# A change to a kernel

A Trainium2 kernel in raw Bass. Each change is traced through the code before it is run; then its result is given, and at the end why.

## The inputs

From the reference program:

~~~python
kernel_name = 'mk_macaron_d1_jaxref_r8_dc1da6'
~~~

The reference program's inputs, by name, type and shape:

~~~text
L0_attn_x: float32 [16, 256, 128]
L0_attn_Wq: float32 [128, 1024]
L0_attn_Wk: float32 [128, 1024]
L0_attn_Wv: float32 [128, 1024]
L0_attn_Wo: float32 [1024, 128]
L0_ffn_Wr: float32 [128, 8]
L0_ffn_br: float32 [8]
L0_ffn_W1: float32 [8, 128, 512]
L0_ffn_b1: float32 [8, 512]
L0_ffn_W2: float32 [8, 512, 128]
L0_ffn_b2: float32 [8, 128]
~~~

## The kernel

This version passes the check below. Parts that the changes do not touch are left out, as marked.

~~~python
from contextlib import ExitStack
import concourse.bass as bass
from concourse import mybir
F32 = mybir.dt.float32
F32R = mybir.dt.float32r
I32 = mybir.dt.int32
U32 = mybir.dt.uint32
ALU = mybir.AluOpType
ACT = mybir.ActivationFunctionType
AX = mybir.AxisListType
P = 128
BATCH, SEQ, D = 16, 256, 128
HEADS, HEAD = 16, 64
EXPERTS, DFF = 8, 512
TILES = BATCH * SEQ // P
QT = SEQ // P
PARTS = 2
PT = TILES // PARTS
NGP = PT + EXPERTS
NG = PARTS * NGP
FC = DFF // P
HALF = HEADS // 2
PAIRS = HALF // 2
EPS = 1e-5
ROW = 4
RING = 4
C_ID, C_LOW, C_ONE = 0, P, 2 * P
C_ROPE = 3 * P
C_DESC = C_ROPE + 4 * QT * HEAD
C_THR = C_DESC + EXPERTS
C_TIX = C_THR + PT
C_ALL = C_TIX + NGP
# ... lines 33 to 59 left out
def macaron_kernel(nc, x, wq, wk, wv, wo, wr, br, w1, b1, w2, b2, consts, out):
    x_t = x.rearrange("b (n p) d -> p (b n) d", p=P)
    out_t = out.rearrange("b (n p) d -> p (b n) d", p=P)
    grouped_x = [nc.dram_tensor(f"grouped_x{k}", [NGP * P, D], F32).ap() for k in range(PARTS)]
    grouped_y = [nc.dram_tensor(f"grouped_y{k}", [NGP * P, D], F32).ap() for k in range(PARTS)]
    with ExitStack() as ctx:
        def sb(name, shape, dt=F32):
            return ctx.enter_context(nc.sbuf_tensor(name, shape, dt))
        def sem(name):
            return ctx.enter_context(nc.semaphore(name))
        bank = [ctx.enter_context(nc.psum_tensor(f"bank{n}", [P, 512], F32)) for n in range(8)]
        con = sb("con", [P, C_ALL])
        X = sb("X", [P, TILES, D])
        XN = sb("XN", [P, TILES, D])
# ... lines 74 to 81 left out
        ones = sb("ones", [P, PT * EXPERTS])
# ... lines 83 to 86 left out
        stats = sb("stats", [P, TILES, 6])
        mv = sb("mv", [P, TILES, 2])
        ln = sb("ln", [P, 6, TILES])
        rstd = ln[:, 5, :]
        XNT = sb("XNT", [P, 2, ROW * P])
        R = sb("R", [P, 8, TILES * EXPERTS])
# ... lines 93 to 96 left out
        place = sb("place", [P, TILES], U32)
        half_gate = sb("half_gate", [P, TILES])
        XG = sb("XG", [P, RING, D])
        XT = sb("XT", [P, 2, P])
        shared = sb("shared", [P, 4 * DFF])
        Hs = shared[:, 0:2 * DFF].rearrange("p (r f) -> p r f", r=2)
        HT = shared[:, 2 * DFF:4 * DFF].rearrange("p (r c t) -> p r c t", r=2, c=FC)
        Y = sb("Y", [P, RING, D])
# ... lines 105 to 112 left out
        V = sb("V", [P, 2, QT, 512])
# ... lines 114 to 116 left out
        E = sb("E", [P, 4, QT, SEQ])
        ET = sb("ET", [P, 2, QT * SEQ])
        OT = shared[:, :].rearrange("p (j s) -> p j s", j=HEADS // 2)
# ... lines 120 to 122 left out
        def table(kind, which, tt):
            at = C_ROPE + ((2 * kind + which) * QT + tt) * HEAD
            return con[:, at:at + HEAD]
# ... lines 126 to 136 left out
        dve_step = sem("dve_step")
        out_done = sem("out_done")
        steps = [0]
        def link(eng, ins):
            ins.then_inc(dve_step, 1)
            steps[0] += 1
            eng.wait_ge(dve_step, steps[0])
        class Sems:
            pass
        def ffn_sems(n):
            s = Sems()
            s.var_ready = sem(f"f{n}_var_ready")
            s.sqrt_ready = sem(f"f{n}_sqrt_ready")
            s.normed = sem(f"f{n}_normed")
            s.turned = sem(f"f{n}_turned")
            s.turned_out = sem(f"f{n}_turned_out")
            s.logits = sem(f"f{n}_logits")
            s.shifted = sem(f"f{n}_shifted")
            s.exped = sem(f"f{n}_exped")
            s.onehot = sem(f"f{n}_onehot")
            s.ranked = sem(f"f{n}_ranked")
            s.routed = sem(f"f{n}_routed")
            s.scattered = [sem(f"f{n}_scattered{k}") for k in range(PARTS)]
            s.xg_in = [sem(f"f{n}_xg_in{r}") for r in range(RING)]
            s.xt_mm = sem(f"f{n}_xt_mm")
            s.xt_out = sem(f"f{n}_xt_out")
            s.h_mm = sem(f"f{n}_h_mm")
            s.h_out = sem(f"f{n}_h_out")
# ... lines 165 to 168 left out
            s.y_stored = [sem(f"f{n}_y_stored{r}") for r in range(RING)]
            s.gathered = [sem(f"f{n}_gathered{r}") for r in range(TILES // ROW)]
            s.added = sem(f"f{n}_added")
            s.measured = sem(f"f{n}_measured")
            return s
        ffn = [ffn_sems(0), ffn_sems(1)]
        ln2_var = sem("ln2_var")
        ln2_sqrt = sem("ln2_sqrt")
# ... lines 177 to 197 left out
        wo_added = sem("wo_added")
        attn_done = wo_added
        block = ctx.enter_context(nc.Block())
        def ffn_load_store(sp, s):
            def load(part, j, r, free):
                if free is not None:
                    sp.wait_ge(s.xt_mm, free)
                sp.dma_start(XG[:, r, :], grouped_x[part][bass.ds((j - part * NGP) * P, P), :]).then_inc(s.xg_in[r], 16)
            def store(part, j, r):
                sp.wait_ge(s.y_out, j + 1)
                sp.dma_start(grouped_y[part][bass.ds((j - part * NGP) * P, P), :], Y[:, r, :]).then_inc(s.y_stored[r], 16)
            behind = 2 * RING
            for part in range(PARTS):
# ... lines 211 to 226 left out
        def ffn_tensor(pe, s, n):
            for part in range(PARTS):
# ... lines 229 to 245 left out
                pe.matmul(bank[3][:, cols], lower, R[:, 3, cols], start=True, stop=True)
                pe.matmul(bank[4][:, cols], ones_sq, R[:, 3, cols], start=True, stop=True).then_inc(s.ranked, 1)
            def turn_x(j, r, q):
                pe.wait_ge(s.xg_in[r], (q + 1) * 16)
                if not (isinstance(j, int) and j == 0):
                    pe.wait_ge(s.xt_out, j)
                pe.transpose(bank[0][:, 0:P], XG[:, r, :], ident).then_inc(s.xt_mm, 1)
            experts = [pe.alloc_register(f"f{n}_expert{r}") for r in range(RING)]
            def load_expert(q, r):
                pe.reg_load(experts[r % RING], expert_of[0:1, bass.ds(q * RING + r, 1)])
            def expert(r):
                return pe.snap(experts[r % RING], min_val=0, max_val=EXPERTS - 1)
            def slot(q, r, w1=True, th=True, tx=True, w2=True, ahead=True):
                j, p = q * RING + r, r % 2
                if w1:
                    e = expert(r)
                    pe.wait_ge(s.xt_out, j + 1)
                    if not (isinstance(j, int) and j < 2):
                        pe.wait_ge(s.h_out, j - 1)
                    pe.matmul(bank[1 + p][:, :], XT[:, p, :], W1[:, bass.ds(e * DFF, DFF)],
                              start=True, stop=True).then_inc(s.h_mm, 1)
                    if ahead:
                        load_expert(q, r + 1)
                if th:
                    pe.wait_ge(s.h_out, j)
                    if not (isinstance(j, int) and j < 3):
                        pe.wait_ge(s.ht_out, j - 2)
                    for c in range(FC):
                        mm = pe.transpose(bank[3 + (1 - p)][:, c * P:(c + 1) * P],
                                          Hs[:, 1 - p, c * P:(c + 1) * P], ident)
                    mm.then_inc(s.ht_mm, 1)
                if tx:
                    turn_x(j + 2, (r + 2) % RING, q + (r + 2) // RING)
                if w2:
                    e2 = expert(r - 2)
                    pe.wait_ge(s.ht_out, j - 1)
                    if not (isinstance(j, int) and j < 4):
                        pe.wait_ge(s.y_out, j - 3)
                    for c in range(FC):
                        mm = pe.matmul(bank[5 + p][:, 0:D], HT[:, p, c, :],
                                       W2[:, bass.ds(e2 * (FC * D) + c * D, D)],
                                       start=(c == 0), stop=(c == FC - 1))
                    mm.then_inc(s.y_mm, 1)
            pe.wait_ge(s.routed, PARTS)
            if n == 0:
                pe.wait_ge(ffn_w_in, 32)
# ... lines 292 to 299 left out
            for r in range(RING):
                slot(NG // RING - 1, r, tx=r < 2, ahead=r < RING - 1)
            slot(NG // RING, 0, w1=False, tx=False)
            slot(NG // RING, 1, w1=False, th=False, tx=False)
        def logits(pe, s, g):
            pe.wait_ge(s.turned_out, g + 1)
            for k in range(ROW):
                t = g * ROW + k
                mm = pe.matmul(bank[2][:, t * EXPERTS:(t + 1) * EXPERTS], XNT[:, g % 2, k * P:(k + 1) * P],
                               Wr[:, :], start=True, stop=True)
            mm.then_inc(s.logits, 1)
        def of_part(part):
            return slice(part * PT, (part + 1) * PT)
        def act_sqrt(act, part, var_ready, count, sqrt_ready):
            act.wait_ge(var_ready, count)
            act.activation(ln[:, 1, of_part(part)], ln[:, 0, of_part(part)], ACT.Sqrt).then_inc(sqrt_ready, 1)
        def ffn_scalar(act, s):
            for part in range(PARTS):
                act_sqrt(act, part, s.var_ready, part + 1, s.sqrt_ready)
                for g in range(part * PT // ROW, (part + 1) * PT // ROW):
                    act.wait_ge(s.turned, g + 1)
                    if g >= 2:
                        act.wait_ge(s.logits, g - 1)
                    act.activation(XNT[:, g % 2, :], bank[g % 2][:, :], ACT.Copy).then_inc(s.turned_out, 1)
                cols = slice(part * PT * EXPERTS, (part + 1) * PT * EXPERTS)
                act.wait_ge(s.shifted, part + 1)
                act.activation(R[:, 4, cols], R[:, 1, cols], ACT.Exp).then_inc(s.exped, 1)
            def copy_x(j, p):
                act.wait_ge(s.xt_mm, j + 1)
                if not (isinstance(j, int) and j < 2):
                    act.wait_ge(s.h_mm, j - 1)
                act.activation(XT[:, p, :], bank[0][:, 0:P], ACT.Copy).then_inc(s.xt_out, 1)
            def slot(j, p, xt=True):
                act.wait_ge(s.h_mm, j + 1)
                if not (isinstance(j, int) and j < 2):
                    act.wait_ge(s.ht_mm, j - 1)
                act.activation(Hs[:, p, :], bank[1 + p][:, :], ACT.Copy).then_inc(s.h_out, 1)
                if xt:
                    copy_x(j + 2, p)
            copy_x(0, 0)
            copy_x(1, 1)
            slot(0, 0)
            slot(1, 1)
            with act.Fori(1, NG // 2 - 1) as q:
                for p in range(2):
                    slot(q * 2 + p, p)
            slot(NG - 2, 0, xt=False)
            slot(NG - 1, 1, xt=False)
        def norm_stats(dve, part, s_var, s_sqrt, count):
            for t in range(part * PT, (part + 1) * PT):
                ins = dve.bn_aggr(mv[:, t, :], stats[:, t, :])
            link(dve, ins)
            sl = of_part(part)
            link(dve, dve.tensor_scalar(ln[:, 0, sl], mv[:, sl, 1], EPS, None, ALU.add))
            dve.drain().then_inc(s_var, 1)
            dve.wait_ge(s_sqrt, count)
            link(dve, dve.reciprocal(ln[:, 2, sl], ln[:, 1, sl]))
            link(dve, dve.tensor_tensor(ln[:, 3, sl], ln[:, 0, sl], ln[:, 2, sl], ALU.mult))
            link(dve, dve.tensor_tensor(ln[:, 4, sl], ln[:, 1, sl], ln[:, 3, sl], ALU.add))
            link(dve, dve.tensor_scalar(ln[:, 3, sl], ln[:, 4, sl], 0.5, None, ALU.mult))
            link(dve, dve.reciprocal(rstd[:, sl], ln[:, 3, sl]))
        def row_stats(dve, n, part):
            for t in range(part * PT, (part + 1) * PT):
                if n == 0 and t % 8 == 0:
                    dve.wait_ge(x_in[t // 8], 16)
                ins = dve.bn_stats(stats[:, t, :], X[:, t, :])
            link(dve, ins)
        def normalise(dve, s, part):
            norm_stats(dve, part, s.var_ready, s.sqrt_ready, part + 1)
            for t in range(part * PT, (part + 1) * PT):
                dve.tensor_scalar(XN[:, t, :], X[:, t, :], mv[:, t, 0:1], rstd[:, t:t + 1],
                                  ALU.subtract, ALU.mult).then_inc(s.normed, 1)
        def ffn_vector(dve, s, n):
            row_stats(dve, n, 0)
            normalise(dve, s, 0)
            row_stats(dve, n, 1)
            for part in range(PARTS):
                if part == 1:
                    normalise(dve, s, part)
                route(dve, s, n, part)
            multiply(dve, s, n)
        def route(dve, s, n, part):
            if n == 0 and part == 0:
                dve.wait_ge(b1_turned, 1)
                dve.tensor_copy(b1_col[:, :], bank[5][:, 0:EXPERTS * FC]).then_inc(b1_set, 1)
                dve.wait_ge(b1_set, 1)
                dve.wait_ge(con_in, 16)
                dve.wait_ge(small_in, 16 * 4)
            def te(ap):
                return ap.rearrange("p (t e) -> p t e", e=EXPERTS)
            def et(ap):
                return ap.rearrange("p (e t) -> p e t", t=PT)
            def by_tile(v):
                return v.unsqueeze(2).to_broadcast([P, PT, EXPERTS])
            full = [P, PT, EXPERTS]
            desc = con[:, C_DESC:C_DESC + EXPERTS].unsqueeze(1).to_broadcast(full)
            sl = of_part(part)
            cols = slice(part * PT * EXPERTS, (part + 1) * PT * EXPERTS)
            lg, sh, cand, oh, ex, cnt, inc, exc = (R[:, k, cols] for k in range(8))
            mx, cm, se = (small[:, k, sl] for k in range(3))
            n_of, n_tiles, upto, before, adj = (small[:, k, part * PT:part * PT + EXPERTS] for k in range(3, 8))
            place_f, gate = small[:, 8, sl], small[:, 9, sl]
            dve.wait_ge(s.logits, (part + 1) * PT // ROW)
            link(dve, dve.tensor_tensor(te(lg), te(bank[2][:, cols]),
                                        br_all[:, :].unsqueeze(1).to_broadcast(full), ALU.add))
            link(dve, dve.tensor_reduce(mx, te(lg), AX.X, ALU.max))
            dve.tensor_tensor(te(sh), te(lg), by_tile(mx), ALU.subtract).then_inc(s.shifted, 1)
            link(dve, dve.tensor_tensor(te(cand), te(lg), by_tile(mx), ALU.is_equal))
            link(dve, dve.tensor_tensor(te(cand), te(cand), desc, ALU.mult))
            link(dve, dve.tensor_reduce(cm, te(cand), AX.X, ALU.max))
            dve.tensor_tensor(te(oh), te(cand), by_tile(cm), ALU.is_equal).then_inc(s.onehot, 1)
            dve.wait_ge(s.exped, part + 1)
            link(dve, dve.tensor_reduce(se, te(ex), AX.X, ALU.add))
            link(dve, dve.reciprocal(gate, se))
            link(dve, dve.tensor_scalar(half_gate[:, sl], gate, 0.5, None, ALU.mult))
            dve.wait_ge(s.ranked, part + 1)
            link(dve, dve.tensor_copy(et(cnt), te(bank[4][:, cols]).rearrange("p t e -> p e t")))
            dve.wait_ge(const_set, 2)
            link(dve, dve.tensor_tensor_scan(inc, ones[:, :], cnt, 0.0, ALU.mult, ALU.add))
            link(dve, dve.tensor_tensor(exc, inc, cnt, ALU.subtract))
            link(dve, dve.tensor_reduce(n_of, et(cnt), AX.X, ALU.add))
            thr = con[:, C_THR:C_THR + PT].unsqueeze(1).to_broadcast([P, EXPERTS, PT])
            link(dve, dve.tensor_tensor(et(sh), n_of.unsqueeze(2).to_broadcast([P, EXPERTS, PT]), thr, ALU.is_gt))
            link(dve, dve.tensor_reduce(n_tiles, et(sh), AX.X, ALU.add))
            link(dve, dve.tensor_tensor_scan(upto, ones[:, 0:EXPERTS], n_tiles, 0.0, ALU.mult, ALU.add))
            link(dve, dve.tensor_tensor(before, upto, n_tiles, ALU.subtract))
            link(dve, dve.scalar_tensor_tensor(out=adj, in0=before, scalar=float(P), in1=et(exc)[:, :, 0],
                                               op0=ALU.mult, op1=ALU.subtract))
            link(dve, dve.tensor_tensor(et(inc), et(exc), adj.unsqueeze(2).to_broadcast([P, EXPERTS, PT]), ALU.add))
            link(dve, dve.tensor_tensor(te(sh), te(bank[3][:, cols]),
                                        et(inc).rearrange("p e t -> p t e"), ALU.add))
            link(dve, dve.tensor_tensor(sh, sh, oh, ALU.mult))
            link(dve, dve.tensor_reduce(place_f, te(sh), AX.X, ALU.add))
            link(dve, dve.tensor_copy(place[:, sl], place_f))
            tiles = slice(part * NGP, (part + 1) * NGP)
            le = [P, NGP, EXPERTS - 1]
            link(dve, dve.tensor_tensor(first_le[:, part, :, :], upto[:, 0:EXPERTS - 1].unsqueeze(1).to_broadcast(le),
                                        con[:, C_TIX:C_TIX + NGP].unsqueeze(2).to_broadcast(le), ALU.is_le))
            link(dve, dve.tensor_reduce(expert_f[:, tiles], first_le[:, part, :, :], AX.X, ALU.add))
            dve.tensor_copy(expert_of[:, tiles], expert_f[:, tiles]).then_inc(s.routed, 1)
        def add_back(dve, s, t):
            row = slice(t, t + 1) if isinstance(t, int) else bass.ds(t, 1)
            dve.scalar_tensor_tensor(out=X[:, row, :].squeeze(1), in0=XN[:, row, :].squeeze(1),
                                     scalar=half_gate[:, row], in1=X[:, row, :].squeeze(1),
                                     op0=ALU.mult, op1=ALU.add).then_inc(s.added, 1)
        def multiply(dve, s, n):
            dve.wait_ge(s.routed, PARTS)
            def expert_at(j):
                return dve.value_load(expert_of[0:1, bass.ds(j, 1)], min_val=0, max_val=EXPERTS - 1)
            def relu(j, p):
                e = expert_at(j)
                dve.wait_ge(s.ht_mm, j + 1)
                if not (isinstance(j, int) and j < 2):
                    dve.wait_ge(s.y_mm, j - 1)
                for c in range(FC):
                    ins = dve.tensor_scalar(HT[:, p, c, :], bank[3 + p][:, c * P:(c + 1) * P],
                                            b1_col[:, bass.ds(e * FC + c, 1)], 0.0, ALU.add, ALU.max)
                ins.then_inc(s.ht_out, 1)
                return e
            def add_b2(j, r, e, stores):
                dve.wait_ge(s.y_mm, j + 1)
                if stores is not None:
                    dve.wait_ge(s.y_stored[r], stores * 16)
                dve.tensor_tensor(Y[:, r, :], bank[5 + r % 2][:, 0:D], b2_all[:, bass.ds(e * D, D)],
                                  ALU.add).then_inc(s.y_out, 1)
            for j in range(RING):
                e_now = relu(j, j % 2)
                if j >= 1:
                    add_b2(j - 1, j - 1, e_last, None)
                e_last = e_now
            back = NG // RING - PT // RING
            for first, end, groups in ((1, back, ()), (back, back + PT // RING // 2, (0, 1)),
                                       (back + PT // RING // 2, NG // RING, (2, 3))):
                for g in groups:
                    dve.wait_ge(s.gathered[g], 16 * ROW)
                with dve.Fori(first, end) as q:
                    for r in range(RING):
                        if r == 0:
                            e_last = expert_at(q * RING - 1)
                        e_now = relu(q * RING + r, r % 2)
                        add_b2(q * RING + (r - 1), (r - 1) % RING, e_last, q if r else q - 1)
                        e_last = e_now
                        if groups:
                            t = (q - back) * RING + r
                            add_back(dve, s, t)
                            if n == 0:
                                dve.wait_ge(s.added, t + 1)
                                dve.bn_stats(stats[:, bass.ds(t, 1), :].squeeze(1),
                                             X[:, bass.ds(t, 1), :].squeeze(1)).then_inc(s.measured, 1)
            add_b2(NG - 1, RING - 1, expert_at(NG - 1), NG // RING - 1)
        def ffn_gpsimd(pool, s, n):
            for part in range(PARTS):
                pool.wait_ge(s.routed, part + 1)
                if n == 0 and part == 0:
                    pool.wait_ge(zero_fill, 16 * PARTS)
                for t in range(part * PT, (part + 1) * PT):
                    pool.indirect_dma_start(out=grouped_x[part], out_offset=bass.IndirectOffsetOnAxis(ap=place[:, t:t + 1], axis=0),
                                            in_=XN[:, t, :], in_offset=None).then_inc(s.scattered[part], 16)
            if n == 0:
                pool.wait_ge(attn_w_in, 16 * 7)
                pool.tensor_copy(w_hi[:, :, :], w_raw[:, :, :]).then_inc(w_hi_set, 1)
                pool.wait_ge(w_hi_set, 1)
                pool.tensor_tensor(w_lo[:, :, :], w_raw[:, :, :], w_hi[:, :, :].bitcast(F32),
                                   ALU.subtract).then_inc(w_lo_set, 1)
            results_stored(pool, s, 0)
            for t in range(PT):
                gather(pool, s, t)
            if n == 1:
                results_stored(pool, s, 1)
                for t in range(PT, TILES):
                    gather(pool, s, t)
        def results_stored(pool, s, part):
            for r in range(RING):
                pool.wait_ge(s.y_stored[r], 16 * (part + 1) * (NGP // RING))
            pool.wait_ge(s.scattered[part], 16 * PT)
        def gather(pool, s, t):
            pool.indirect_dma_start(out=XN[:, t, :], out_offset=None, in_=grouped_y[t // PT],
                                    in_offset=bass.IndirectOffsetOnAxis(ap=place[:, t:t + 1], axis=0)
                                    ).then_inc(s.gathered[t // ROW], 16)
        WO_BANK, TX_BANK = 6, 0
        REST_AT = 6
        V_AT = ((4, 5), (4, 6))
        PROB_LAG, TURN_LAG, PV_LAG = 2, 3, 4
        def behind(b, h, lag):
            return (b - 1, h - lag + HEADS) if h < lag else (b, h - lag)
        def pe_turn_x(pe, b, first=False):
            pe.wait_ge(xn_set, b + 1)
            if not first:
                pe.wait_ge(v_set, 4 * b - 1)
            for t in range(QT):
                mm = pe.transpose(bank[TX_BANK][:, t * P:(t + 1) * P], xn[:, t, :], ident)
            mm.then_inc(xT_mm, 1)
        def pe_project(pe, tau, half, m):
# ... lines 533 to 535 left out
            if m == 0:
                pe.wait_ge(xT_lo_set, (tau - half) // 2 + 1 if isinstance(tau, int) else tau[1] + 1)
                if half == 1:
                    pe.wait_ge(v_set, 2 * n - 1)
# ... lines 540 to 547 left out
            mm.then_inc(proj_mm, 1)
        def pe_turn_qk(pe, n, half, j, wo_before=None):
            if j == 0:
                pe.wait_ge(rot_set, 4 * n + 4)
            if not (isinstance(n, int) and n == 0 and j == 0):
                pe.wait_ge(qk_lo_set, 4 * n + j)
            if wo_before is not None:
                pe.wait_ge(wo_added, wo_before)
            for kind in range(2):
                for t in range(QT):
                    mm = pe.transpose(bank[6][:, (kind * QT + t) * P:(kind * QT + t + 1) * P],
                                      rot[:, kind, t, j * P:(j + 1) * P], ident)
            mm.then_inc(turn_mm, 1)
        def pe_scores(pe, b, h, first=False):
            half, i = h // HALF, h % HALF
            j, at = i // 2, HEAD * (i % 2)
# ... lines 564 to 573 left out
            mm.then_inc(score_mm, 1)
        def pe_turn_e(pe, b, h, first=False):
            pe.wait_ge(prob_set, HEADS * b + h + 1)
            if not first:
                pe.wait_ge(et_set, HEADS * b + h - 1)
            for kt in range(QT):
                for t in range(QT):
                    mm = pe.transpose(bank[4 + h % 2][:, kt * SEQ + t * P:kt * SEQ + (t + 1) * P],
                                      E[:, h % 4, t, kt * P:(kt + 1) * P], ident)
            mm.then_inc(et_mm, 1)
        def pe_pv(pe, b, h, first=False):
            half, i = h % HEADS // HALF, h % HALF
            at = HEAD * (i % 2)
            pe.wait_ge(et_set, HEADS * b + h + 1)
            if i == 0:
                pe.wait_ge(v_set, 4 * b + 2 * half + 2)
            if i % 2 == 0 and not first:
                pe.wait_ge(ot_set, 8 * b + h // 2)
            for kt in range(QT):
                mm = pe.matmul(bank[7][at:at + HEAD, 0:SEQ], V[:, half, kt, i * HEAD:(i + 1) * HEAD],
                               ET[:, h % 2, kt * SEQ:(kt + 1) * SEQ], start=(kt == 0), stop=(kt == QT - 1))
            mm.then_inc(pv_mm, 1)
        def pe_wo(pe, b, b_prev, last=False):
            pe.wait_ge(ot_set, 8 * (b_prev + 1))
            if not last:
                pe.wait_ge(qk_lo_set, 8 * b + 4)
            for t in range(QT):
                for j in range(HEADS // 2):
                    mm = pe.matmul(bank[WO_BANK][:, t * D:(t + 1) * D], OT[:, j, t * P:(t + 1) * P], Wo[:, j, :],
                                   start=(j == 0), stop=(j == HEADS // 2 - 1))
            mm.then_inc(wo_mm, 1)
        def pe_batch(pe, b, first=False, last=False):
            for half in range(2):
                prep = not (last and half == 1)
# ... lines 608 to 643 left out
        def act_hi(act, n, half, j):
            act.wait_ge(turn_mm, 4 * n + j + 1)
            act.activation(qk_hi[:, half, j, :, :], bank[6][:, :].rearrange("p (k s) -> p k s", k=2),
                           ACT.Copy).then_inc(qk_hi_set, 1)
        def act_v(act, n, half, t):
            act.wait_ge(proj_mm, 6 * n + 5 + t)
            act.activation(V[:, half, t, :], bank[t % 2][:, :], ACT.Copy).then_inc(v_set, 1)
        def act_x_hi(act, b):
            act.wait_ge(xT_mm, b + 1)
            act.activation(xT_hi[:, :], bank[TX_BANK][:, 0:SEQ], ACT.Copy).then_inc(xT_hi_set, 1)
        def act_ot(act, b, j, first=False):
            act.wait_ge(pv_mm, HEADS * b + 2 * j + 2)
            if not first:
                act.wait_ge(wo_mm, b)
            act.activation(OT[:, j, :], bank[7][:, 0:SEQ], ACT.Copy).then_inc(ot_set, 1)
        def act_et(act, b, h, first=False):
            act.wait_ge(et_mm, HEADS * b + h + 1)
            if not first:
                act.wait_ge(pv_mm, HEADS * b + h - 1)
            act.activation(ET[:, h % 2, :], bank[4 + h % 2][:, :], ACT.Copy).then_inc(et_set, 1)
        def act_exp(act, b, h, first=False):
            act.wait_ge(max_set, HEADS * b + h + 1)
            if not first:
                act.wait_ge(et_mm, HEADS * b + h - 3)
            for t in range(QT):
                ins = act.activation(E[:, h % 4, t, :], bank[2 + h % 2][:, t * SEQ:(t + 1) * SEQ], ACT.Exp,
                                     bias=negmax[:, h % 2, t:t + 1], accum_out=total[:, h % 2, t:t + 1])
            ins.then_inc(exp_set, 1)
        def act_batch(act, b, first=False, last=False):
            for half in range(2):
                prep = not (last and half == 1)
                tau = 2 * b + half + 1
                tgt = 1 - half
                for i in range(HALF):
                    h = HALF * half + i
                    if i == 0 or i == 3:
                        act_hi(act, 2 * b + half, half, 2 if i == 0 else 3)
                    if prep and i >= 6:
                        act_hi(act, tau, tgt, i - 6)
                    if h % 2 == 0 and not (first and h < PV_LAG + 2):
                        eb, eh = behind(b, h, PV_LAG + 2)
                        act_ot(act, eb, eh // 2, first=first)
                    if not (first and h < 1):
                        act_exp(act, *behind(b, h, 1), first=first and h < 5)
                    if not (first and h < TURN_LAG):
                        act_et(act, *behind(b, h, TURN_LAG), first=first and h - TURN_LAG < 2)
                    if prep and i in V_AT[half]:
                        act_v(act, tau, tgt, V_AT[half].index(i))
                    if half == 0 and i == 6 and not last:
                        act_x_hi(act, b + 1)
        def attention_scalar(act):
            act_sqrt(act, 0, ln2_var, 1, ln2_sqrt)
            act_x_hi(act, 0)
            for t in range(QT):
                act_v(act, 0, 0, t)
            for j in range(PAIRS - 2):
                act_hi(act, 0, 0, j)
            act_batch(act, 0, first=True)
            with act.Fori(1, REST_AT) as b:
                act_batch(act, b)
            act_sqrt(act, 1, ln2_var, 2, ln2_sqrt)
            with act.Fori(REST_AT, BATCH - 1) as b:
                act_batch(act, b)
            act_batch(act, BATCH - 1, last=True)
            for h in range(HEADS, HEADS + PV_LAG + 1):
                if h == HEADS:
                    act_exp(act, BATCH - 1, HEADS - 1)
                if h % 2 == 0:
                    act_ot(act, BATCH - 1, (h - PV_LAG - 2) // 2)
                if h - TURN_LAG < HEADS:
                    act_et(act, BATCH - 1, h - TURN_LAG)
        def dve_xn(dve, b, first=False):
            if not first:
                dve.wait_ge(xT_mm, b)
            for t in range(QT):
                tile = b * QT + t
                ins = dve.tensor_scalar(xn[:, t, :], X[:, bass.ds(tile, 1), :].squeeze(1) if not isinstance(b, int) else X[:, tile, :],
                                        mv[:, bass.ds(tile, 1), 0:1].squeeze(1), rstd[:, bass.ds(tile, 1)],
                                        ALU.subtract, ALU.mult)
            ins.then_inc(xn_set, 1)
        def dve_x_lo(dve, b):
            dve.wait_ge(xT_hi_set, b + 1)
            dve.tensor_tensor(xT_lo[:, :], bank[TX_BANK][:, 0:SEQ], xT_hi[:, :].bitcast(F32),
                              ALU.subtract).then_inc(xT_lo_set, 1)
        def dve_rope(dve, n, half, m, first=False):
            kind, t = m // QT, m % QT
            dve.wait_ge(proj_mm, 6 * n + m + 1)
            if not (first and m < 2):
                dve.wait_ge(rot_set, 4 * n + m - 1)
            src = bank[m % 2][:, :]
            pb = m % 2
            dve.tensor_tensor(rot_u[:, pb, :].rearrange("p (h d) -> p h d", d=HEAD),
                              src.rearrange("p (h d) -> p h d", d=HEAD),
                              table(kind, 0, t).unsqueeze(1).to_broadcast([P, HALF, HEAD]), ALU.mult)
            dve.tensor_tensor(rot_w[:, pb, :].rearrange("p (h j d) -> p h j d", j=2, h=HALF)[:, :, ::-1, :],
                              src.rearrange("p (h j d) -> p h j d", j=2, h=HALF),
                              table(kind, 1, t).rearrange("p (j d) -> p j d", j=2).unsqueeze(1)
                              .to_broadcast([P, HALF, 2, HEAD // 2]), ALU.mult).then_inc(rope_w, 1)
        def dve_lo(dve, n, half, j):
            dve.wait_ge(qk_hi_set, 4 * n + j + 1)
            dve.tensor_tensor(qk_lo[:, half, j, :, :], bank[6][:, :].rearrange("p (k s) -> p k s", k=2),
                              qk_hi[:, half, j, :, :].bitcast(F32), ALU.subtract).then_inc(qk_lo_set, 1)
        def dve_max(dve, b, h):
            dve.wait_ge(score_mm, HEADS * b + h + 1)
            dve.tensor_reduce(negmax[:, h % 2, :], bank[2 + h % 2][:, :].rearrange("p (t s) -> p t s", t=QT),
                              AX.X, ALU.max, negate=True).then_inc(max_set, 1)
        def dve_prob(dve, b, h):
            dve.wait_ge(exp_set, HEADS * b + h + 1)
            dve.reciprocal(recip[:, h % 2, :], total[:, h % 2, :]).then_inc(recip_set, 1)
            dve.wait_ge(recip_set, HEADS * b + h + 1)
            for t in range(QT):
                ins = dve.tensor_scalar(E[:, h % 4, t, :], E[:, h % 4, t, :], recip[:, h % 2, t:t + 1], None, ALU.mult)
            ins.then_inc(prob_set, 1)
        def dve_wo(dve, b):
            dve.wait_ge(wo_mm, b + 1)
            xs = X[:, bass.ds(b * QT, QT), :]
            dve.tensor_tensor(xs, bank[WO_BANK][:, 0:QT * D].rearrange("p (t d) -> p t d", t=QT), xs,
                              ALU.add).then_inc(wo_added, 1)
        def dve_batch(dve, b, first=False, last=False):
            for half in range(2):
                prep = not (last and half == 1)
                tau = 2 * b + half + 1
                tgt = 1 - half
                for i in range(HALF):
                    h = HALF * half + i
                    if i == 0 or i == 4:
                        dve_lo(dve, 2 * b + half, half, 2 if i == 0 else 3)
                    if prep and i >= 6:
                        dve_lo(dve, tau, tgt, i - 6)
                    if not (first and h < PROB_LAG):
                        dve_prob(dve, *behind(b, h, PROB_LAG))
                    dve_max(dve, b, h)
                    if half == 0 and i == 5 and not first:
                        dve_wo(dve, b - 1)
                    if half == 0 and i == 4 and not last:
                        dve_xn(dve, b + 1)
                    if prep and i < 4:
                        dve_rope(dve, tau, tgt, i)
                    if half == 0 and i == 6 and not last:
                        dve_x_lo(dve, b + 1)
        def attention_vector(dve):
            dve.wait_ge(ffn[0].measured, PT)
            norm_stats(dve, 0, ln2_var, ln2_sqrt, 1)
            dve_xn(dve, 0, first=True)
            dve_x_lo(dve, 0)
            for m in range(4):
                dve_rope(dve, 0, 0, m, first=True)
            for j in range(PAIRS - 2):
                dve_lo(dve, 0, 0, j)
            dve_batch(dve, 0, first=True)
            with dve.Fori(1, REST_AT) as b:
                dve_batch(dve, b)
            for g in range(PT // ROW, TILES // ROW):
                dve.wait_ge(ffn[0].gathered[g], 16 * ROW)
            for t in range(PT, TILES):
                add_back(dve, ffn[0], t)
            dve.wait_ge(ffn[0].added, TILES)
            row_stats(dve, 1, 1)
            norm_stats(dve, 1, ln2_var, ln2_sqrt, 2)
            with dve.Fori(REST_AT, BATCH - 1) as b:
                dve_batch(dve, b)
            dve_batch(dve, BATCH - 1, last=True)
            for h in range(HEADS - PROB_LAG, HEADS):
                dve_prob(dve, BATCH - 1, h)
            dve_wo(dve, BATCH - 1)
            dve.wait_ge(wo_added, BATCH)
        def pool_rot(pool, n, m):
            pool.wait_ge(rope_w, 4 * n + m + 1)
            if m == 0 and not (isinstance(n, int) and n == 0):
                pool.wait_ge(turn_mm, 4 * n)
            pool.tensor_tensor(rot[:, m // QT, m % QT, :], rot_u[:, m % 2, :], rot_w[:, m % 2, :],
                               ALU.add).then_inc(rot_set, 1)
        def attention_gpsimd(pool):
            pool.wait_ge(ffn[0].added, PT)
            for m in range(4):
                pool_rot(pool, 0, m)
            results_stored(pool, ffn[0], 1)
            for n in range(1, 1 + PT // 4):
                for m in range(4):
                    pool_rot(pool, n, m)
                    gather(pool, ffn[0], PT + (n - 1) * 4 + m)
            with pool.Fori(1 + PT // 4, 2 * BATCH) as n:
                for m in range(4):
                    pool_rot(pool, n, m)
        @block.sync
        def _(sp):
            sp.dma_start(con[:, :], consts).then_inc(con_in, 16)
            for g in range(4):
                sp.dma_start(X[:, 8 * g:8 * g + 8, :], x_t[:, 8 * g:8 * g + 8, :]).then_inc(x_in[g], 16)
            sp.dma_start(Wr[:, :], wr).then_inc(small_in, 16)
            sp.dma_start(br_all[:, :], br.rearrange("(a e) -> a e", a=1).to_broadcast([P, EXPERTS])).then_inc(small_in, 16)
            sp.dma_start(b1_rows[:, :], b1.rearrange("e (c p) -> (e c) p", p=P)).then_inc(small_in, 16)
            sp.dma_start(b2_all[:, :], b2.rearrange("(a e) d -> a (e d)", a=1).to_broadcast([P, EXPERTS * D])
                         ).then_inc(small_in, 16)
            sp.wait_ge(const_set, 1)
            for k in range(PARTS):
                sp.dma_start(grouped_x[k].rearrange("(n p) d -> p n d", p=P),
                             zero[:, :].unsqueeze(1).to_broadcast([P, NGP, D])).then_inc(zero_fill, 16)
            sp.dma_start(W1[:, :].rearrange("p (e f) -> p e f", e=EXPERTS), w1.rearrange("e p f -> p e f")
                         ).then_inc(ffn_w_in, 16)
            sp.dma_start(W2[:, :].rearrange("p (e c d) -> p e c d", e=EXPERTS, c=FC),
                         w2.rearrange("e (c p) d -> p e c d", p=P)).then_inc(ffn_w_in, 16)
            for k, w in enumerate((wq, wk, wv)):
                for half in range(2):
                    sp.dma_start(w_raw[:, 2 * k + half, :], w[:, 512 * half:512 * half + 512]).then_inc(attn_w_in, 16)
            sp.dma_start(Wo[:, :, :], wo.rearrange("(j p) d -> p j d", p=P)).then_inc(attn_w_in, 16)
            ffn_load_store(sp, ffn[0])
            ffn_load_store(sp, ffn[1])
            for g in range(TILES // ROW):
                sp.wait_ge(ffn[1].added, ROW * (g + 1))
                sp.dma_start(out_t[:, ROW * g:ROW * g + ROW, :], X[:, ROW * g:ROW * g + ROW, :]).then_inc(out_done, 16)
            sp.wait_ge(out_done, 16 * (TILES // ROW))
        @block.tensor
        def _(pe):
            pe.wait_ge(con_in, 16)
            ffn_tensor(pe, ffn[0], 0)
            attention_tensor(pe)
            ffn_tensor(pe, ffn[1], 1)
        @block.scalar
        def _(act):
            ffn_scalar(act, ffn[0])
            attention_scalar(act)
            ffn_scalar(act, ffn[1])
        @block.vector
        def _(dve):
            dve.memset(zero[:, :], 0.0).then_inc(const_set, 1)
            dve.memset(ones[:, :], 1.0).then_inc(const_set, 1)
            ffn_vector(dve, ffn[0], 0)
            attention_vector(dve)
            ffn_vector(dve, ffn[1], 1)
            for t in range(PT, TILES):
                if t % ROW == 0:
                    dve.wait_ge(ffn[1].gathered[t // ROW], 16 * ROW)
                add_back(dve, ffn[1], t)
        @block.gpsimd
        def _(pool):
            ffn_gpsimd(pool, ffn[0], 0)
            attention_gpsimd(pool)
            ffn_gpsimd(pool, ffn[1], 1)
def even_odd(w):
    return w.reshape(D, HEADS, HEAD // 2, 2).transpose(0, 1, 3, 2).reshape(D, HEADS * HEAD)
def kernel(L0_attn_x, L0_attn_Wq, L0_attn_Wk, L0_attn_Wv, L0_attn_Wo, L0_ffn_Wr, L0_ffn_br, L0_ffn_W1, L0_ffn_b1,
# ... lines 886 to 897 left out
    args = [nc.dram_tensor(name, a.shape, mybir.dt.from_np(a.dtype), kind="ExternalInput").ap()
            for name, a in arrays.items()]
    out = nc.dram_tensor("out_0", (BATCH, SEQ, D), F32, kind="ExternalOutput").ap()
# ... lines 901 to 904 left out
~~~

## The check

Each version is built for the chip and then run in the instruction-level simulator with its race detector on. The run must end, and the outputs must be finite and agree with the reference within bounds. A version can fail by a data race, a semaphore race, a deadlock, NaN or inf, wrong values, a read of memory that it has not written, or a refusal by the build. The simulator fills memory that was never written with NaN and refuses most reads of bytes that still belong to an earlier tile.

## Change 1, to the kernel above

~~~diff
--- before.py
+++ after.py
@@ -155,6 +155,7 @@
             s.exped = sem(f"f{n}_exped")
             s.onehot = sem(f"f{n}_onehot")
             s.ranked = sem(f"f{n}_ranked")
+            s.placed = sem(f"f{n}_placed")
             s.routed = sem(f"f{n}_routed")
             s.scattered = [sem(f"f{n}_scattered{k}") for k in range(PARTS)]
             s.xg_in = [sem(f"f{n}_xg_in{r}") for r in range(RING)]
@@ -310,12 +311,15 @@
             mm.then_inc(s.logits, 1)
         def of_part(part):
             return slice(part * PT, (part + 1) * PT)
-        def act_sqrt(act, part, var_ready, count, sqrt_ready):
+        def act_sqrt(act, sl, var_ready, count, sqrt_ready):
             act.wait_ge(var_ready, count)
-            act.activation(ln[:, 1, of_part(part)], ln[:, 0, of_part(part)], ACT.Sqrt).then_inc(sqrt_ready, 1)
-        def ffn_scalar(act, s):
+            act.activation(ln[:, 1, sl], ln[:, 0, sl], ACT.Sqrt).then_inc(sqrt_ready, 1)
+        def ffn_scalar(act, s, n):
             for part in range(PARTS):
-                act_sqrt(act, part, s.var_ready, part + 1, s.sqrt_ready)
+                if n == 0:
+                    act_sqrt(act, of_part(part), s.var_ready, part + 1, s.sqrt_ready)
+                elif part == 0:
+                    act_sqrt(act, slice(0, TILES), s.var_ready, 1, s.sqrt_ready)
                 for g in range(part * PT // ROW, (part + 1) * PT // ROW):
                     act.wait_ge(s.turned, g + 1)
                     if g >= 2:
@@ -345,11 +349,7 @@
                     slot(q * 2 + p, p)
             slot(NG - 2, 0, xt=False)
             slot(NG - 1, 1, xt=False)
-        def norm_stats(dve, part, s_var, s_sqrt, count):
-            for t in range(part * PT, (part + 1) * PT):
-                ins = dve.bn_aggr(mv[:, t, :], stats[:, t, :])
-            link(dve, ins)
-            sl = of_part(part)
+        def norm_stats(dve, sl, s_var, s_sqrt, count):
             link(dve, dve.tensor_scalar(ln[:, 0, sl], mv[:, sl, 1], EPS, None, ALU.add))
             dve.drain().then_inc(s_var, 1)
             dve.wait_ge(s_sqrt, count)
@@ -358,25 +358,41 @@
             link(dve, dve.tensor_tensor(ln[:, 4, sl], ln[:, 1, sl], ln[:, 3, sl], ALU.add))
             link(dve, dve.tensor_scalar(ln[:, 3, sl], ln[:, 4, sl], 0.5, None, ALU.mult))
             link(dve, dve.reciprocal(rstd[:, sl], ln[:, 3, sl]))
-        def row_stats(dve, n, part):
+        def row_stats(dve, part):
             for t in range(part * PT, (part + 1) * PT):
-                if n == 0 and t % 8 == 0:
+                if t % 8 == 0:
                     dve.wait_ge(x_in[t // 8], 16)
                 ins = dve.bn_stats(stats[:, t, :], X[:, t, :])
             link(dve, ins)
+        def aggregate(dve, tiles):
+            for t in tiles:
+                ins = dve.bn_aggr(mv[:, t, :], stats[:, t, :])
+            link(dve, ins)
         def normalise(dve, s, part):
-            norm_stats(dve, part, s.var_ready, s.sqrt_ready, part + 1)
             for t in range(part * PT, (part + 1) * PT):
                 dve.tensor_scalar(XN[:, t, :], X[:, t, :], mv[:, t, 0:1], rstd[:, t:t + 1],
                                   ALU.subtract, ALU.mult).then_inc(s.normed, 1)
         def ffn_vector(dve, s, n):
-            row_stats(dve, n, 0)
-            normalise(dve, s, 0)
-            row_stats(dve, n, 1)
-            for part in range(PARTS):
-                if part == 1:
+            if n == 0:
+                for part in range(PARTS):
+                    row_stats(dve, part)
+                    if part == 1:
+                        route(dve, s, n, 0)
+                    aggregate(dve, range(part * PT, (part + 1) * PT))
+                    norm_stats(dve, of_part(part), s.var_ready, s.sqrt_ready, part + 1)
                     normalise(dve, s, part)
-                route(dve, s, n, part)
+                route(dve, s, n, 1)
+            else:
+                dve.wait_ge(wo_added, BATCH)
+                for t in range(TILES - QT, TILES):
+                    ins = dve.bn_stats(stats[:, t, :], X[:, t, :])
+                link(dve, ins)
+                aggregate(dve, range(TILES - QT, TILES))
+                norm_stats(dve, slice(0, TILES), s.var_ready, s.sqrt_ready, 1)
+                normalise(dve, s, 0)
+                normalise(dve, s, 1)
+                route(dve, s, n, 0)
+                route(dve, s, n, 1)
             multiply(dve, s, n)
         def route(dve, s, n, part):
             if n == 0 and part == 0:
@@ -408,10 +424,6 @@
             link(dve, dve.tensor_tensor(te(cand), te(cand), desc, ALU.mult))
             link(dve, dve.tensor_reduce(cm, te(cand), AX.X, ALU.max))
             dve.tensor_tensor(te(oh), te(cand), by_tile(cm), ALU.is_equal).then_inc(s.onehot, 1)
-            dve.wait_ge(s.exped, part + 1)
-            link(dve, dve.tensor_reduce(se, te(ex), AX.X, ALU.add))
-            link(dve, dve.reciprocal(gate, se))
-            link(dve, dve.tensor_scalar(half_gate[:, sl], gate, 0.5, None, ALU.mult))
             dve.wait_ge(s.ranked, part + 1)
             link(dve, dve.tensor_copy(et(cnt), te(bank[4][:, cols]).rearrange("p t e -> p e t")))
             dve.wait_ge(const_set, 2)
@@ -430,13 +442,17 @@
                                         et(inc).rearrange("p e t -> p t e"), ALU.add))
             link(dve, dve.tensor_tensor(sh, sh, oh, ALU.mult))
             link(dve, dve.tensor_reduce(place_f, te(sh), AX.X, ALU.add))
-            link(dve, dve.tensor_copy(place[:, sl], place_f))
+            dve.tensor_copy(place[:, sl], place_f).then_inc(s.placed, 1)
             tiles = slice(part * NGP, (part + 1) * NGP)
             le = [P, NGP, EXPERTS - 1]
             link(dve, dve.tensor_tensor(first_le[:, part, :, :], upto[:, 0:EXPERTS - 1].unsqueeze(1).to_broadcast(le),
                                         con[:, C_TIX:C_TIX + NGP].unsqueeze(2).to_broadcast(le), ALU.is_le))
             link(dve, dve.tensor_reduce(expert_f[:, tiles], first_le[:, part, :, :], AX.X, ALU.add))
             dve.tensor_copy(expert_of[:, tiles], expert_f[:, tiles]).then_inc(s.routed, 1)
+            dve.wait_ge(s.exped, part + 1)
+            link(dve, dve.tensor_reduce(se, te(ex), AX.X, ALU.add))
+            link(dve, dve.reciprocal(gate, se))
+            link(dve, dve.tensor_scalar(half_gate[:, sl], gate, 0.5, None, ALU.mult))
         def add_back(dve, s, t):
             row = slice(t, t + 1) if isinstance(t, int) else bass.ds(t, 1)
             dve.scalar_tensor_tensor(out=X[:, row, :].squeeze(1), in0=XN[:, row, :].squeeze(1),
@@ -489,7 +505,7 @@
             add_b2(NG - 1, RING - 1, expert_at(NG - 1), NG // RING - 1)
         def ffn_gpsimd(pool, s, n):
             for part in range(PARTS):
-                pool.wait_ge(s.routed, part + 1)
+                pool.wait_ge(s.placed, part + 1)
                 if n == 0 and part == 0:
                     pool.wait_ge(zero_fill, 16 * PARTS)
                 for t in range(part * PT, (part + 1) * PT):
@@ -517,7 +533,7 @@
                                     in_offset=bass.IndirectOffsetOnAxis(ap=place[:, t:t + 1], axis=0)
                                     ).then_inc(s.gathered[t // ROW], 16)
         WO_BANK, TX_BANK = 6, 0
-        REST_AT = 6
+        REST_AT = 1 + PT // 4
         V_AT = ((4, 5), (4, 6))
         PROB_LAG, TURN_LAG, PV_LAG = 2, 3, 4
         def behind(b, h, lag):
@@ -692,7 +708,7 @@
                     if half == 0 and i == 6 and not last:
                         act_x_hi(act, b + 1)
         def attention_scalar(act):
-            act_sqrt(act, 0, ln2_var, 1, ln2_sqrt)
+            act_sqrt(act, of_part(0), ln2_var, 1, ln2_sqrt)
             act_x_hi(act, 0)
             for t in range(QT):
                 act_v(act, 0, 0, t)
@@ -701,7 +717,8 @@
             act_batch(act, 0, first=True)
             with act.Fori(1, REST_AT) as b:
                 act_batch(act, b)
-            act_sqrt(act, 1, ln2_var, 2, ln2_sqrt)
+            act_sqrt(act, of_part(1), ln2_var, 2, ln2_sqrt)
+            act.activation(ln[:, 4, 0:1], ones[:, 0:1], ACT.Exp)
             with act.Fori(REST_AT, BATCH - 1) as b:
                 act_batch(act, b)
             act_batch(act, BATCH - 1, last=True)
@@ -759,7 +776,12 @@
             xs = X[:, bass.ds(b * QT, QT), :]
             dve.tensor_tensor(xs, bank[WO_BANK][:, 0:QT * D].rearrange("p (t d) -> p t d", t=QT), xs,
                               ALU.add).then_inc(wo_added, 1)
-        def dve_batch(dve, b, first=False, last=False):
+        def dve_measure(dve, b):
+            dve.wait_ge(wo_added, b + 1)
+            for t in range(QT):
+                row = bass.ds(b * QT + t, 1)
+                dve.bn_stats(stats[:, row, :].squeeze(1), X[:, row, :].squeeze(1)).then_inc(ffn[1].measured, 1)
+        def dve_batch(dve, b, first=False, last=False, rest=False):
             for half in range(2):
                 prep = not (last and half == 1)
                 tau = 2 * b + half + 1
@@ -781,9 +803,18 @@
                         dve_rope(dve, tau, tgt, i)
                     if half == 0 and i == 6 and not last:
                         dve_x_lo(dve, b + 1)
+                    if half == 0 and i == 7 and not first:
+                        dve_measure(dve, b - 1)
+                    if half == 1 and i >= 4 and rest:
+                        t = PT + (b - 1) * 4 + (i - 4)
+                        add_back(dve, ffn[0], t)
+                        dve.wait_ge(ffn[0].added, t + 1)
+                        dve.bn_stats(stats[:, bass.ds(t, 1), :].squeeze(1),
+                                     X[:, bass.ds(t, 1), :].squeeze(1)).then_inc(ffn[0].measured, 1)
         def attention_vector(dve):
             dve.wait_ge(ffn[0].measured, PT)
-            norm_stats(dve, 0, ln2_var, ln2_sqrt, 1)
+            aggregate(dve, range(PT))
+            norm_stats(dve, of_part(0), ln2_var, ln2_sqrt, 1)
             dve_xn(dve, 0, first=True)
             dve_x_lo(dve, 0)
             for m in range(4):
@@ -791,20 +822,20 @@
             for j in range(PAIRS - 2):
                 dve_lo(dve, 0, 0, j)
             dve_batch(dve, 0, first=True)
-            with dve.Fori(1, REST_AT) as b:
-                dve_batch(dve, b)
             for g in range(PT // ROW, TILES // ROW):
                 dve.wait_ge(ffn[0].gathered[g], 16 * ROW)
-            for t in range(PT, TILES):
-                add_back(dve, ffn[0], t)
-            dve.wait_ge(ffn[0].added, TILES)
-            row_stats(dve, 1, 1)
-            norm_stats(dve, 1, ln2_var, ln2_sqrt, 2)
+            with dve.Fori(1, REST_AT) as b:
+                dve_batch(dve, b, rest=True)
+            dve.wait_ge(ffn[0].measured, TILES)
+            aggregate(dve, range(PT, TILES))
+            norm_stats(dve, of_part(1), ln2_var, ln2_sqrt, 2)
             with dve.Fori(REST_AT, BATCH - 1) as b:
                 dve_batch(dve, b)
             dve_batch(dve, BATCH - 1, last=True)
             for h in range(HEADS - PROB_LAG, HEADS):
                 dve_prob(dve, BATCH - 1, h)
+            dve.wait_ge(ffn[1].measured, TILES - QT)
+            aggregate(dve, range(TILES - QT))
             dve_wo(dve, BATCH - 1)
             dve.wait_ge(wo_added, BATCH)
         def pool_rot(pool, n, m):
@@ -818,11 +849,12 @@
             for m in range(4):
                 pool_rot(pool, 0, m)
             results_stored(pool, ffn[0], 1)
-            for n in range(1, 1 + PT // 4):
+            for n in range(1, 3):
                 for m in range(4):
                     pool_rot(pool, n, m)
-                    gather(pool, ffn[0], PT + (n - 1) * 4 + m)
-            with pool.Fori(1 + PT // 4, 2 * BATCH) as n:
+                for t in range(PT + (n - 1) * PT // 2, PT + n * PT // 2):
+                    gather(pool, ffn[0], t)
+            with pool.Fori(3, 2 * BATCH) as n:
                 for m in range(4):
                     pool_rot(pool, n, m)
         @block.sync
@@ -861,9 +893,9 @@
             ffn_tensor(pe, ffn[1], 1)
         @block.scalar
         def _(act):
-            ffn_scalar(act, ffn[0])
+            ffn_scalar(act, ffn[0], 0)
             attention_scalar(act)
-            ffn_scalar(act, ffn[1])
+            ffn_scalar(act, ffn[1], 1)
         @block.vector
         def _(dve):
             dve.memset(zero[:, :], 0.0).then_inc(const_set, 1)
~~~

### Trace

1. The hunks in order.
   - `ffn_sems`: new semaphore `placed`.
   - `act_sqrt`: takes a slice. `ffn_scalar` takes `n`; for n = 1 there is one Sqrt over `slice(0, TILES)`.
   - `norm_stats`: loses `bn_aggr`, which becomes `aggregate`; `row_stats` loses `n`; `normalise` loses its `norm_stats` call.
   - `ffn_vector`: one order for n = 0, another for n = 1 (two `bn_stats`, one wide `norm_stats`).
   - `route`: the `exped` wait and the three ops making `half_gate` move from before `ranked` to the end; the `place` copy now increments `placed`.
   - `ffn_gpsimd`: the scatter waits on `placed`, not `routed`.
   - `REST_AT`: 6 becomes 1 + 16//4 = 5.
   - `attention_scalar`: a new Exp from `ones[:, 0:1]` to `ln[:, 4, 0:1]`.
   - `dve_measure`: new; `dve_batch` gains it and the `rest` add-backs.
   - `attention_vector`: gathers awaited before the first loop; aggregates on `ffn[0].measured` and `ffn[1].measured`.
   - `attention_gpsimd`: gathers 16..31 in two blocks of eight; loop starts at 3.

2. Sqrt and var counts. For n = 0 the vector side drains into `var_ready` twice and waits `sqrt_ready` 1 and 2; ACT does two Sqrts. For n = 1 there is one drain and one Sqrt, with both waits at 1. The ln slices have 32 columns on both sides. These pair up.

3. Order in `ffn_vector`, n = 0: stats 0, aggregate 0, norm 0, normalise 0, stats 1, `route` 0, aggregate 1, norm 1, normalise 1, `route` 1. ACT does Sqrt 0, groups 0..3, Exp 0, Sqrt 1, groups 4..7, Exp 1. `route` 0 needs `logits` 4, which needs only part 0, so no cycle shows in the printed lines. For n = 1 both normalises precede `route` 0; `normalise` waits on nothing, so nothing blocks there either.

4. `route`: which waits went with the moved block? The block began `dve.wait_ge(s.exped, part + 1)`. Question: did it protect more than `ex`? The slots are `lg, sh, cand, oh, ex, cnt, inc, exc = (R[:, k, cols] for k in range(8))`, so `sh` is `R[:, 1, cols]` and `ex` is `R[:, 4, cols]`. ACT runs `act.activation(R[:, 4, cols], R[:, 1, cols], ACT.Exp).then_inc(s.exped, 1)`: it reads `sh` after `shifted` reaches part + 1.

   The vector engine writes `sh` with the subtraction that increments `shifted`. Later it writes the same columns with `dve.tensor_tensor(et(sh), n_of.unsqueeze(2)..., thr, ALU.is_gt)`, then with `tensor_tensor(te(sh), te(bank[3][:, cols]), ...)`, then with `sh * oh`. Before the change `exped` came ahead of all three. After it, the wait stands behind the last `routed` increment.

5. Trace part 0, where `cols` is 0..127. `shifted` goes to 1; ACT may start reading `R[:, 1, 0:128]`. The vector engine makes `cand`, `cm` and `oh` (`onehot` 1), waits `ranked` 1, copies `cnt`, waits `const_set` 2 (met at start), scans, subtracts, reduces `n_of`, and writes `et(sh)`.

   Does any wait between carry ACT's Exp? `link` waits only on `dve_step`, incremented by the vector engine. `ranked` is incremented by PE's `matmul(bank[4][:, cols], ones_sq, R[:, 3, cols], ...)`, whose operands are `oh` and constants. Lines 229 to 245, where PE's waits before it stand, are left out; nothing printed gives PE a need for `ex` or for `exped`. The `logits` wait precedes `shifted`, so it cannot order an Exp that itself waits on `shifted`. The Trainium skill's overview says the engines run in parallel and synchronize only through semaphores, and calls unsynchronized concurrent access to one memory a real hazard. On the printed lines the read of `R[:, 1]` by ACT and the write by the vector engine have no order.

   Part 1 repeats this on columns 128..255, and FFN 1 on both parts. In FFN 0, ACT must still switch from Sqrt to Exp tables around this point, so the read can well be late. If it is, the Exp reads 0/1 flags and `se` is wrong, but the access pair is unordered whatever the timing.

6. `placed`: the copy to `place` increments it, and the scatter needs `place` and `XN`, both written earlier on the vector queue; `place_f` was linked. `half_gate` is linked at the end of `route`, before `multiply`. `expert_of` users still wait `routed`, PARTS. Closed.

7. `rest` add-backs: b = 1 gives t = 16..19, b = 2 gives 20..23, b = 4 gives 28..31. `added` stands at 16 before b = 1, so the wait t + 1 = 17 fits; at the end `added` and `measured` are 32. Batch 4 prepares `dve_xn(5)`, tiles 10 and 11, inside part 0's `rstd`; tile 16 is first needed by batch 8, after REST_AT = 5. Correct.

8. Early gather wait: the vector engine waits all gathers after batch 0. Pool needs `pool_rot(2, 0)` first: `turn_mm` 8 and `rope_w` 9. Rope for n = 2 and the last turns of n = 1 fall in batch 0, half 1 (`dve_lo` at i = 4 is `j = 3`), so Pool can reach gathers 24..31 without batch 1. PE's side, `pe_batch`, is partly left out; no cycle shows.

9. `dve_measure`: b = 1..15 measures batches 0..14, giving 30 = TILES - QT. Each waits `wo_added` b + 1 after `dve_wo(b)` at i = 5. Tiles 0..15 of `stats` were aggregated before, and tiles 16..31 before batch 5; batch 8 is measured in batch 9. FFN 1 then measures 30 and 31. No clash.

10. The dummy Exp writes `ln[:, 4, 0]`, while the vector engine's second norm writes columns 16..31. FFN 1's write of column 0 follows `sqrt_ready` from a later ACT instruction, and ACT's queue is strict FIFO per the Trainium skill's PSUM page. `ones` was set long before. Fine.

11. Weighing: one fault stands, the unordered reuse of `sh` against ACT's Exp, first met in FFN 0, `route` 0. It lies ahead of every attention change and needs no particular schedule to be seen by a race detector. Wrong values are a possible consequence, but later. The forecast is a data race, with the unseen PE waits as the only reservation.

Verdict before the run: it fails with a data race (chance of passing: 5 in 100).

### Result

The version failed with a data race.

~~~text
RaceCondition: Single-core race (core 0)
WRITE(R) without proper synchronization with prior op READ(R) which is Activation instruction #6, but this WRITE is only synchronized with Activation instructions through #5.
Prior Instruction I-3585 : ACT Activation wait:S[f0_shifted]>=1 out=[dt.float32@R_set+1024:[[2048, 128], [1, 128]]] in=[dt.float32@R_set+256:[[2048, 128], [1, 128]], 0, 1, 0] func=ActivationFunctionType.Exp  update:S[f0_exped]++1
Current Instruction I-4693 : DVE TensorTensor wait:S[dve_step]>=18 out=[dt.float32@R_set+256:[[2048, 128], [1, 128]]] in=[dt.float32@small_set+96:[[384, 128], [1, 8], [0, 16]], dt.float32@con_set+904:[[944, 128], [0, 8], [1, 16]]] op=AluOpType.is_gt  update:S[dve_step]++1
~~~

## Trying a fix

Steps 4 and 5 already found this. The message's prior READ is Activation #6, the FFN 0 Exp on `R_set+256`, which is `R[:, 1, 0:128]`; its WRITE is `route`'s `is_gt` into `et(sh)`, synchronized only through #5. The `exped` wait must precede that write.

~~~diff
--- before.py
+++ after.py
@@ -432,4 +432,5 @@
             link(dve, dve.tensor_reduce(n_of, et(cnt), AX.X, ALU.add))
             thr = con[:, C_THR:C_THR + PT].unsqueeze(1).to_broadcast([P, EXPERTS, PT])
+            dve.wait_ge(s.exped, part + 1)
             link(dve, dve.tensor_tensor(et(sh), n_of.unsqueeze(2).to_broadcast([P, EXPERTS, PT]), thr, ALU.is_gt))
             link(dve, dve.tensor_reduce(n_tiles, et(sh), AX.X, ALU.add))
@@ -450,5 +451,4 @@
             link(dve, dve.tensor_reduce(expert_f[:, tiles], first_le[:, part, :, :], AX.X, ALU.add))
             dve.tensor_copy(expert_of[:, tiles], expert_f[:, tiles]).then_inc(s.routed, 1)
-            dve.wait_ge(s.exped, part + 1)
             link(dve, dve.tensor_reduce(se, te(ex), AX.X, ALU.add))
             link(dve, dve.reciprocal(gate, se))
~~~

The wait now precedes all three later writes of `sh`, in both parts and both FFNs, and still precedes the read of `ex`. The gate arithmetic stays after `routed`. Exp needs only `shifted` and earlier ACT work, which already finished before this point in the passing kernel, so no cycle arises, and no count changes. The remaining risk is a fault hidden behind the first in the attention changes, such as the early gather wait or `dve_measure`; their printed counts close. Chance of passing: 88 in 100.

The patched version passed the check.

The pass confirms that the named write and any race it hid are gone in the simulator; the patched version was not run on a chip. The patch cures the fault, but `placed`, and so the scatter, again waits for Exp. "The `exped` wait must precede that write" holds only while the write goes to `sh`: `cand`, free after the `oh` comparison, could hold the three results instead.

## Why change 1 failed

The rule comes from the Trainium skill's overview: engines synchronize only through semaphores, and unsynchronized access to the same memory is a real hazard. Before the change, `dve.wait_ge(s.exped, part + 1)` stood ahead of `ranked` and so ahead of every reuse of `sh`. A chip could be harmed: a late Exp would read overwritten values, making `se` and `half_gate` wrong (not run).

The trace in hindsight. The forecast before the run was right. Steps 4 and 5 decided it, by asking what the moved `exped` wait had protected besides `ex`. The numbers hold on recount: `logits` 4, columns 0..127, tiles 16..31 over batches 1..4, 30 measured tiles, and `turn_mm` 8 and `rope_w` 9 for `pool_rot(2, 0)`. Step 8 stops short there: gathers 24..31 stand behind all four `pool_rot(2, m)`, so Pool needs `rope_w` up to 12, which the rope of batch 0, half 1 also gives.

Step 5 left open PE's unseen waits before `ranked`; the message settles that, since it finds no order with the Exp at the `is_gt` write. Step 8 rested partly on the left-out lines of `pe_batch`. The patched version keeps the early gather wait, `dve_measure` and the dummy Exp, so in the simulator those places neither hang nor race.

To carry over. When a wait is moved together with the operation that consumes its result, check whether it also kept a later write off the buffer the other engine was still reading, here the scratch reuse of `sh`.
